# Expert FFN tile loop: the residual split of the transposed activations (`xT_lo`) moved from the vector engine to GpSimd, with a deeper tile load-ahead and a matching drain

A Trainium2 kernel in raw Bass, reviewed for correctness before it was run.

## The reference

~~~python
import numpy as np
import jax
import jax.numpy as jnp
def _softmax(x, axis=-1):
    return jax.nn.softmax(x, axis=axis)
def _gelu(x):
    return jax.nn.gelu(x, approximate=True)
def _silu(x):
    return jax.nn.silu(x)
def _sigmoid(x):
    return jax.nn.sigmoid(x)
def _layernorm(x, axis=-1, eps=1e-05):
    m = jnp.mean(x, axis=axis, keepdims=True)
    v = jnp.var(x, axis=axis, keepdims=True)
    return (x - m) / jnp.sqrt(v + eps)
def _scatter_add(tgt, idx, src, axis=0):
    return tgt.at[idx].add(src)
def _segment_sum(src, seg, n):
    return jax.ops.segment_sum(src, seg, n)
kernel_name = 'mk_xattn_ffn_d1_seqx_r4_75c39f'
def setup_inputs(seed: int=0):
    np.random.seed(seed)
    _w = jnp.asarray
    def _rec_inputs():
        import jax
        import jax.numpy as jnp
        _rk = jax.random.key(seed)
        x = -0.000125 + 0.9999 * jax.random.normal(jax.random.fold_in(_rk, 1), (8, 256, 512), jnp.float32)
        _lenS = 256 - jax.random.randint(jax.random.fold_in(_rk, 7), (8,), 0, max(1, 256 // 4) + 1, jnp.int32)
        _lenS2 = 256 - jax.random.randint(jax.random.fold_in(_rk, 8), (8,), 0, max(1, 256 // 4) + 1, jnp.int32)
        _ctx_2048P = jax.random.normal(jax.random.fold_in(_rk, 11), (8, 16, 512), jnp.float32)
        _ctx_2048c = jax.random.dirichlet(jax.random.fold_in(_rk, 511), 0.3 * jnp.ones((16,), jnp.float32), (8, 256))
        _ctx_2048t = jnp.einsum('bsk,bkd->bsd', _ctx_2048c, _ctx_2048P)
        _ctx_2048t = _ctx_2048t * jax.lax.rsqrt(jnp.mean(jnp.square(_ctx_2048t)) + 1e-12) * 0.953939
        ctx_2048 = -1.52775e-05 + 0.999936 * (_ctx_2048t + 0.3 * jax.random.normal(jax.random.fold_in(_rk, 611), (8, 256, 512), jnp.float32))
        return (x, ctx_2048)
    x, ctx_2048 = _rec_inputs()
    def _L0_xattn_setup():
        import jax, jax.numpy as jnp
        import numpy as np
        B, DIM1, DIM2, LATENT, T = (16, 256, 256, 128, 512)
        LN_EPS = 1e-05
        key = jax.random.key(seed)
        ks = jax.random.split(key, 8)
        def xavier(k, shape):
            fan_out, fan_in = shape
            std = float(np.sqrt(2.0 / (fan_in + fan_out)))
            return jax.random.normal(k, shape, dtype=jnp.float32) * std
        return {'input1': jax.random.normal(ks[0], (B, DIM1, T), dtype=jnp.float32), 'input2': jax.random.normal(ks[1], (B, DIM2, T), dtype=jnp.float32), 'theta_w': xavier(ks[2], (LATENT, DIM2)), 'theta_b': jnp.zeros((LATENT,), jnp.float32), 'phi_w': xavier(ks[3], (LATENT, DIM1)), 'phi_b': jnp.zeros((LATENT,), jnp.float32), 'g_w': xavier(ks[4], (LATENT, DIM1)), 'g_b': jnp.zeros((LATENT,), jnp.float32), 'ln_gamma': jnp.ones((LATENT, T), jnp.float32), 'ln_beta': jnp.zeros((LATENT, T), jnp.float32), 'out_w': xavier(ks[5], (DIM2, LATENT)), 'out_b': jnp.zeros((DIM2,), jnp.float32)}
    _L0_xattn_all = _L0_xattn_setup()
    _L0_xattn_in = {k: v for k, v in _L0_xattn_all.items() if k in ('theta_w', 'theta_b', 'phi_w', 'phi_b', 'g_w', 'g_b', 'ln_gamma', 'ln_beta', 'out_w', 'out_b')}
    del _L0_xattn_all
    def _L0_ffn_setup():
        import jax, jax.numpy as jnp
        import numpy as np
        TOP_K = 8
        NORM_TOPK_PROB = True
        key = jax.random.key(seed)
        k1, k2, k3, k4, k5 = jax.random.split(key, 5)
        B, S, H, E, I = (2, 512, 512, 32, 192)
        scale = 0.02
        return {'x': jax.random.normal(k1, (B, S, H), dtype=jnp.float32), 'gate_w': jax.random.normal(k2, (E, H), dtype=jnp.float32) * scale, 'w_gate': jax.random.normal(k3, (E, H, I), dtype=jnp.float32) * scale, 'w_up': jax.random.normal(k4, (E, H, I), dtype=jnp.float32) * scale, 'w_down': jax.random.normal(k5, (E, I, H), dtype=jnp.float32) * scale}
    _L0_ffn_all = _L0_ffn_setup()
    _L0_ffn_in = {k: v for k, v in _L0_ffn_all.items() if k in ('gate_w', 'w_gate', 'w_up', 'w_down')}
    del _L0_ffn_all
    return {'x': x, 'ctx_2048': ctx_2048, 'L0_xattn_theta_w': _L0_xattn_in['theta_w'], 'L0_xattn_theta_b': _L0_xattn_in['theta_b'], 'L0_xattn_phi_w': _L0_xattn_in['phi_w'], 'L0_xattn_phi_b': _L0_xattn_in['phi_b'], 'L0_xattn_g_w': _L0_xattn_in['g_w'], 'L0_xattn_g_b': _L0_xattn_in['g_b'], 'L0_xattn_ln_gamma': _L0_xattn_in['ln_gamma'], 'L0_xattn_ln_beta': _L0_xattn_in['ln_beta'], 'L0_xattn_out_w': _L0_xattn_in['out_w'], 'L0_xattn_out_b': _L0_xattn_in['out_b'], 'L0_ffn_gate_w': _L0_ffn_in['gate_w'], 'L0_ffn_w_gate': _L0_ffn_in['w_gate'], 'L0_ffn_w_up': _L0_ffn_in['w_up'], 'L0_ffn_w_down': _L0_ffn_in['w_down']}
def reference(x, ctx_2048, L0_xattn_theta_w, L0_xattn_theta_b, L0_xattn_phi_w, L0_xattn_phi_b, L0_xattn_g_w, L0_xattn_g_b, L0_xattn_ln_gamma, L0_xattn_ln_beta, L0_xattn_out_w, L0_xattn_out_b, L0_ffn_gate_w, L0_ffn_w_gate, L0_ffn_w_up, L0_ffn_w_down):
    import jax
    import jax.numpy as jnp
    def _L0_xattn_ref(input1, input2, theta_w, theta_b, phi_w, phi_b, g_w, g_b, ln_gamma, ln_beta, out_w, out_b):
        import jax, jax.numpy as jnp
        import numpy as np
        B, DIM1, DIM2, LATENT, T = (16, 256, 256, 128, 512)
        LN_EPS = 1e-05
        theta_x = jnp.einsum('ld,bdt->btl', theta_w, input2) + theta_b
        phi_x = jnp.einsum('ld,bdt->blt', phi_w, input1) + phi_b[:, None]
        scores = jnp.einsum('btl,bls->bts', theta_x, phi_x)
        p = jax.nn.softmax(scores, axis=-1)
        g_x = jnp.einsum('ld,bdt->btl', g_w, input1) + g_b
        t_x = jnp.einsum('bts,bsl->blt', p, g_x)
        mu = jnp.mean(t_x, axis=(1, 2), keepdims=True)
        var = jnp.var(t_x, axis=(1, 2), keepdims=True)
        h = (t_x - mu) * jax.lax.rsqrt(var + LN_EPS) * ln_gamma + ln_beta
        h = jax.nn.relu(h)
        w_t = jnp.einsum('ol,blt->bot', out_w, h) + out_b[None, :, None]
        return w_t + input2
    def _L0_ffn_ref(x, gate_w, w_gate, w_up, w_down):
        import jax, jax.numpy as jnp
        import numpy as np
        TOP_K = 8
        NORM_TOPK_PROB = True
        B, S, H = x.shape
        E = gate_w.shape[0]
        xt = x.reshape(-1, H)
        T = xt.shape[0]
        router_logits = xt @ gate_w.T
        routing_weights = jax.nn.softmax(router_logits.astype(jnp.float32), axis=-1)
        top_w, top_idx = jax.lax.top_k(routing_weights, TOP_K)
        rows = jnp.arange(T)[:, None]
        full_w = jnp.zeros_like(routing_weights).at[rows, top_idx].set(top_w)
        if NORM_TOPK_PROB:
            denom = jnp.clip(full_w.sum(axis=-1, keepdims=True), 1e-09, None)
            full_w = full_w / denom
        full_w = full_w.astype(x.dtype)
        g = jax.nn.silu(jnp.einsum('th,ehi->eti', xt, w_gate))
        u = jnp.einsum('th,ehi->eti', xt, w_up)
        y = jnp.einsum('eti,eih->eth', g * u, w_down)
        out = jnp.einsum('eth,te->th', y, full_w)
        return out.reshape(B, S, H)
    x = x + _L0_xattn_ref(_layernorm(x, axis=-1), ctx_2048, L0_xattn_theta_w, L0_xattn_theta_b, L0_xattn_phi_w, L0_xattn_phi_b, L0_xattn_g_w, L0_xattn_g_b, L0_xattn_ln_gamma, L0_xattn_ln_beta, L0_xattn_out_w, L0_xattn_out_b)
    x = x + _L0_ffn_ref(_layernorm(x, axis=-1), L0_ffn_gate_w, L0_ffn_w_gate, L0_ffn_w_up, L0_ffn_w_down)
    return x
_drawn_inputs = setup_inputs
def setup_inputs(seed=0):
    import zlib
    import numpy as np
    out = dict(_drawn_inputs(seed))
    spreads = {'L0_xattn_theta_b': (0.0, 0.1),
     'L0_xattn_phi_b': (0.0, 2.0),
     'L0_xattn_g_b': (0.0, 0.1),
     'L0_xattn_ln_gamma': (1.0, 0.2),
     'L0_xattn_ln_beta': (0.0, 0.1),
     'L0_xattn_out_b': (0.0, 0.8)}
    factors = {'L0_ffn_gate_w': 8.0, 'L0_ffn_w_gate': 7.726, 'L0_ffn_w_up': 7.581, 'L0_ffn_w_down': 7.555}
    for name, (base, spread) in spreads.items():
        noise = np.random.default_rng([zlib.crc32(name.encode()), seed]).standard_normal(out[name].shape)
        drawn = base * np.exp(spread * noise) if base else spread * noise
        out[name] = jnp.asarray(drawn.astype(out[name].dtype))
    for name, factor in factors.items():
        out[name] = (out[name] * factor).astype(out[name].dtype)
    return out
~~~

## The kernel before

This version passed the check below.

Parts that the change does not touch are left out, as marked.

~~~python
from contextlib import ExitStack
import concourse.bass as bass
from concourse import mybir
F32 = mybir.dt.float32
ALU = mybir.AluOpType
ACT = mybir.ActivationFunctionType
AX_X = mybir.AxisListType.X
P = 128
EPS = 1e-5
TOPK = 8
LOWEST = -3.0e38
F32R = mybir.dt.float32r
BF16 = mybir.dt.bfloat16
I32 = mybir.dt.int32
def build(nc, x, ctx2, theta_w, theta_b, phi_w, phi_b, g_w, g_b, gamma, beta, out_w, out_b,
          gate_w, w_gate_up, w_down, out):
    NB, D, T = x.shape
    L = theta_w.shape[0]
    E, HC, _, I = w_gate_up.shape
    H, I = HC * P, I // 2
    U = D // P
    NG = NB * U
    TC = T // P
    I2 = I - P
    VARH_AFTER = 2
    WARM, WARM_OUT, WARM_FIRST = 20, 10, 28
    FILL = 3, 2
    LATE = 6
    RAW_AFTER = 2
    assert L == P and H == T
    TOK = NB * D
    REGION = P + TOK
    NT = TOK * TOPK // P + E
    RW = H + E + 1
    LEAST = TOK * TOPK // P
    SLOTS = 8
    G = 32
    LOADS = HC + 1
    assert TOPK == SLOTS and G * HC == P
    NTX = NT + SLOTS
    SPARE = E * REGION
    WCOLS = HC * 2 * I + 2 * H
    GU_END, DA_END = HC * 2 * I, HC * 2 * I + H
# ... lines 44 to 46 left out
    with ExitStack() as es:
        def sb(name, shape, dt=F32):
            return es.enter_context(nc.sbuf_tensor(name, shape, dt))
        def sem(name):
            return es.enter_context(nc.semaphore(name))
        bank = [es.enter_context(nc.psum_tensor(f"bank{i}", [P, 512], F32)) for i in range(8)]
        THETA, PHI, GPROJ, ATT = 4, 5, 6, 7
        OUTP = (PHI, THETA)
        x_all = sb("x_all", [P, NG, T])
        ctx_all = sb("ctx_all", [P, NG, T])
        xnTb = sb("xnTb", [P, U, HC, P])
        token_no = sb("token_no", [P, NG], I32)
        ident = sb("ident", [P, P])
        mean_mat = sb("mean_mat", [P, P])
        projT = sb("projT", [P, 3, U, L])
        outT = sb("outT", [P, D])
        gateT = sb("gateT", [P, HC, E])
        th_b = sb("th_b", [P, 1])
        ph_b = sb("ph_b", [P, 1])
# ... lines 66 to 86 left out
        y_sb = ctx_all[:, 0:4, :]
        xg = x_all[:, 0:SLOTS, :]
        xb = x_all[:, SLOTS:SLOTS + 2, :]
        xw = x_all[:, SLOTS + 2, 0:SLOTS * (E + 1)].rearrange("p (s w) -> p s w", s=SLOTS)
        sil = probT[:, 0:2, 0:I]
        act = probT[:, 2:4, 0:I]
# ... lines 93 to 162 left out
        first_tile = sb("first_tile", [1, NTX], I32)
        tile_token = sb("tile_token", [P, SLOTS], I32)
        w_raw = sb("w_raw", [P, 2, WCOLS])
        w_hi = sb("w_hi", [P, 2, WCOLS], F32R)
        w_lo = sb("w_lo", [P, 2, WCOLS], F32R)
        xT_hi = sb("xT_hi", [P, 2, H], F32R)
        xT_lo = sb("xT_lo", [P, 2, H], F32R)
        aA_hi = sb("aA_hi", [P, 2, P], F32R)
        aA_lo = sb("aA_lo", [P, 2, P], F32R)
        aB = sb("aB", [P, 2, P], F32R)
        x_sorted = nc.dram_tensor("x_sorted", [SPARE + P, RW], F32, kind="Internal").ap()
# ... lines 174 to 183 left out
        turn_cmp_ready turns_ready row_f_ready rows_ready split_found tables_ready
        gate_up_hi gate_up_ready down_hi down_ready xT_ready xT_hi_ready xT_lo_ready gu_done sil_ready act_ready
        actT_done aT_hi_ready aT_lo_ready y_done y_evac dve_passed pool_passed act_passed sp_passed""".split()
        S = {n: sem(n) for n in names}
        xg_loaded = [sem(f"xg_loaded{i}") for i in range(SLOTS)]
        last_scattered = [sem(f"last_scattered{k}") for k in range(TOPK)]
        added = [sem(f"added{i}") for i in range(4)]
# ... lines 191 to 201 left out
        def run_steps(eng, step):
# ... lines 203 to 210 left out
            step(NB + 1, True, False, False, False, False)
        def run_tiles(eng, step):
            turns = load_turns(eng)
            for k in range(SLOTS):
                step(0, k)
            with eng.Fori(1, NT // SLOTS) as eight:
                with eng.If(2 * eight < turns):
                    for k in range(4):
                        step(eight, k)
                with eng.If(2 * eight + 1 < turns):
                    for k in range(4, SLOTS):
                        step(eight, k)
            return turns
        def quarter(eight, k):
            return 2 * eight + k // 4
        def is_before(eight, k, first):
            return type(eight) is int and SLOTS * eight + k < first
        def load_turns(eng):
            return eng.value_load(n_turns[0:1, 0:1], min_val=LEAST // 4, max_val=NT // 4)
        def load_last_turn(eng):
            return eng.value_load(n_turns[0:1, 1:2], min_val=LEAST // 4 - 1, max_val=NT // 4 - 1)
        def wait_added(eng, passed):
# ... lines 233 to 243 left out
        def load_raw(eng, e, s):
            eng.dma_start(w_raw[:, s, 0:GU_END].rearrange("p (c i) -> p c i", c=HC),
                          w_gate_up[bass.ds(e, 1), :, :, :].rearrange("a c p i -> p (a c) i")).then_inc(S["raw_loaded"], 16)
            eng.dma_start(w_raw[:, s, GU_END:WCOLS].rearrange("p (c h) -> p c h", h=H),
                          w_down[bass.ds(e, 1), :, :, :].rearrange("a c p h -> p (a c) h")).then_inc(S["raw_loaded"], 16)
        @block.sync
        def _(sp):
# ... lines 251 to 277 left out
                sp.wait_ge(S["down_ready"], e - 1)
                sp.wait_ge(S["raw_loaded"], 32 * e)
                load_raw(sp, e, e % 2)
            with sp.Fori(NB - 4, NB - 2) as b:
                store_rows(b)
            load_early(2)
            with sp.Fori(NB - 2, NB) as b:
                store_rows(b)
            load_early(3)
            sp.dma_start(out[TOK:TOK + P, :], zero_rows).then_inc(S["rows_stored"], 16)
            sp.wait_ge(S["pad_zeroed"], 32)
            sp.wait_ge(S["rows_ready"], 1)
            sp.wait_ge(S["rows_stored"], 16 * (NB + 1))
            for u in range(U):
                sp.wait_ge(S[f"scattered{u}"], 16 * (TOPK * (NB - 1) - LATE * u))
            row_reg = sp.alloc_register("x_row")
            def load_tile(eight, k):
                n, i = divmod(k, SLOTS)
                sp.reg_load(row_reg, x_row[0:1, bass.ds(SLOTS * eight + k, 1)])
                row = sp.snap(row_reg, min_val=0, max_val=SPARE)
                if is_before(eight, k, TOPK):
                    sp.wait_ge(last_scattered[TOPK - 1 - k], 16 * (U + (TOPK - 1 - k < LATE)))
                else:
                    sp.wait_ge(S["act_ready"], SLOTS * (eight + n - 1) + i + 1)
                rows = x_sorted[bass.ds(row, P), :]
                for g in range(HC):
                    sp.dma_start(xg[G * g:G * g + G, i, :].rearrange("t (b f) -> t b f", b=HC),
                                 rows[:, g * P:(g + 1) * P].rearrange("(b t) f -> t b f", t=G)).then_inc(xg_loaded[i], 16)
                sp.dma_start(xw[:, i, :], rows[:, H:RW]).then_inc(xg_loaded[i], 16)
            for k in range(SLOTS + 2):
                load_tile(0, k)
            sp.wait_ge(S["tables_ready"], 1)
            turns = load_turns(sp)
            with sp.Fori(1, NT // SLOTS) as eight:
                with sp.If(2 * eight < turns):
                    for k in range(2, 6):
                        load_tile(eight, k)
                with sp.If(2 * eight + 1 < turns):
                    for k in range(6, 10):
                        load_tile(eight, k)
            wait_added(sp, "sp_passed")
        @block.gpsimd
        def _(pool):
            pool.memset(ident[:], 0.0).then_inc(S["const_zero"], 1)
            pool.memset(mean_mat[:], 1.0 / P).then_inc(S["const_ready"], 1)
            pool.memset(eps[:], EPS).then_inc(S["const_ready"], 1)
            pool.wait_ge(S["const_zero"], 1)
            pool.affine_select(out=ident[:], in_=ident[:], compare_op=ALU.not_equal, fill=1.0, base=0,
                               pattern=[[-1, P]], channel_multiplier=1).then_inc(S["const_ready"], 1)
            pool.memset(ones_b[:], 1.0).then_inc(S["const_ready"], 1)
            pool.memset(mask_sum[:], 0.0).then_inc(S["const_ready"], 1)
            pool.memset(zero_b[:], 0.0).then_inc(S["const_ready"], 1)
            pool.memset(dve_needs[:, 0:1, :], 0)
            pool.memset(pad_rows[:], 0.0).then_inc(S["const_zero"], 1)
            pool.iota(token_no[:], [[P, NG]], base=0, channel_multiplier=1).then_inc(S["consts_i"], 1)
            pool.wait_ge(S["const_zero"], 2)
            pool.iota(pad_rows[:, RW - 1:RW].bitcast(I32), [[0, 1]], base=TOK, channel_multiplier=1).then_inc(S["const_ready"], 1)
            pool.iota(rowbase_i[:], [[REGION, E]], base=P, channel_multiplier=0).then_inc(S["consts_i"], 1)
            pool.iota(tile_no_i[:], [[1, NTX]], base=0, channel_multiplier=0).then_inc(S["consts_i"], 1)
            pool.wait_ge(S["const_ready"], 7)
            pool.wait_ge(S["consts_i"], 3)
            pool.affine_select(out=tri[:], in_=ones_b[:], compare_op=ALU.is_gt, fill=0.0, base=0,
                               pattern=[[1, P]], channel_multiplier=-1).then_inc(S["consts_f"], 1)
            pool.affine_select(out=tri_incl[:], in_=ones_b[0:E, 0:E], compare_op=ALU.is_ge, fill=0.0, base=0,
                               pattern=[[1, E]], channel_multiplier=-1).then_inc(S["consts_f"], 1)
            pool.tensor_copy(rowbase[:], rowbase_i[:]).then_inc(S["consts_f"], 1)
            pool.tensor_copy(tile_no[:], tile_no_i[:]).then_inc(S["consts_f"], 1)
            def scatter_column(rows, to, u, k, done):
                pool.indirect_dma_start(out=x_sorted, out_offset=bass.IndirectOffsetOnAxis(ap=to[:, u, k:k + 1], axis=0),
                                        in_=rows[:, u, :], in_offset=None).then_inc(done, 16)
            def scatter(b, u, lo, hi):
                if lo == 0:
                    wait_apart(pool, "pool_passed", (S[f"slots_ready{u}"], b + 1), (S[f"xn2_kept{u}"], b + 1))
                for k in range(lo, hi):
                    scatter_column(xn2_kept, slots, u, k, S[f"scattered{u}"])
            def step(b, old, prev, cur, nxt, nxt2):
                if old:
                    scatter(b - 2, 0, 0, TOPK)
                    scatter(b - 2, 1, 0, TOPK)
            with pool.Fori(2, NB - 2) as b:
                step(b, True, True, True, True, True)
            step(NB - 2, True, True, True, True, False)
            step(NB - 1, True, True, True, False, False)
            scatter(NB - 2, 0, 0, TOPK)
            wait_apart(pool, "pool_passed", (S["slots_ready1"], NB - 1), (S["xn2_kept1"], NB - 1))
            for k in reversed(range(LATE, TOPK)):
                scatter_column(xn2_kept, slots, 1, k, S["scattered1"])
            for k in reversed(range(TOPK)):
                if k < LATE:
                    scatter_column(xn2_kept, slots, 1, k, last_scattered[k])
                for u in range(U):
                    if k == TOPK - 1:
                        wait_apart(pool, "pool_passed", (S[f"slots_ready{u}"], NB), (S[f"xn2_kept{u}"], NB))
                    scatter_column(last_rows, last_slots, u, k, last_scattered[k])
            pool.wait_ge(S["tables_ready"], 1)
            pool.wait_ge(S["rows_stored"], 16 * (NB + 1))
            first_reg = pool.alloc_register("first")
            def add_tile(eight, k):
                j, i = SLOTS * eight + k, k % 4
                pool.reg_load(first_reg, first_tile[0:1, bass.ds(j, 1)])
                with pool.If(pool.snap(first_reg, min_val=0, max_val=1) > 0):
                    wait_apart(pool, "pool_passed", *((added[n], 16 * quarter(eight, k) + 16 * (n < i)) for n in range(4)))
                wait_apart(pool, "pool_passed", (S["y_evac"], j + 1))
                pool.indirect_dma_start(out=out, out_offset=bass.IndirectOffsetOnAxis(ap=tile_token[:, k:k + 1], axis=0),
                                        in_=y_sb[:, i, :], in_offset=None, compute_op=ALU.add).then_inc(added[i], 16)
            run_tiles(pool, add_tile)
        @block.scalar
        def _(act_e):
            act_e.dma_start(raw_proj[:, 0, :], theta_w).then_inc(S["proj_loaded"], 16)
            act_e.dma_start(raw_proj[:, 1, :], phi_w).then_inc(S["proj_loaded"], 16)
            act_e.dma_start(raw_proj[:, 2, :], g_w).then_inc(S["proj_loaded"], 16)
            act_e.dma_start(raw_out, out_w.rearrange("(u p) l -> p u l", p=P)).then_inc(S["outw_loaded"], 16)
            act_e.dma_start(raw_gate, gate_w).then_inc(S["gatew_loaded"], 16)
            act_e.dma_start(th_b[:], theta_b.rearrange("(l a) -> l a", a=1)).then_inc(S["vec_loaded"], 16)
            act_e.dma_start(ph_b[:], phi_b.rearrange("(l a) -> l a", a=1)).then_inc(S["vec_loaded"], 16)
            act_e.dma_start(gb_row[:], g_b.rearrange("(a l) -> a l", a=1).to_broadcast([P, L])).then_inc(S["vec_loaded"], 16)
            with nc.allow_non_contiguous_dma(reason="256 biases, once"):
                act_e.dma_start(o_b[:], out_b.rearrange("(u p) -> p u", p=P)).then_inc(S["vec_loaded"], 16)
            act_e.dma_start(gam[:], gamma).then_inc(S["vec_loaded"], 16)
            act_e.dma_start(bet[:], beta).then_inc(S["vec_loaded"], 16)
            act_e.wait_ge(S["const_ready"], 7)
            act_e.preload_act_table_set("natural_log_exp_and_others")
            act_e.activation(act_table[:, 0:1], eps[:], ACT.Exp)
            act_e.wait_ge(S["vec_loaded"], 16 * 6)
            def evac_theta(b):
                act_e.wait_ge(S["theta_done"], b + 1)
                act_e.activation(thX[:], bank[THETA][:], ACT.Identity, bias=th_b[:]).then_inc(S["theta_ready"], 1)
            def guess_rstd(n, lo, hi, *ready):
                for name, count in ready:
                    act_e.wait_ge(S[name], count)
                act_e.activation(ln12[:, lo:hi], var12[:, lo:hi], ACT.Ln).then_inc(S["ln_done"], 1)
                act_e.wait_ge(S["ln_done"], n)
                act_e.activation(guess12[:, lo:hi], ln12[:, lo:hi], ACT.Exp, scale=-0.5).then_inc(S["guess_ready"], 1)
            def guess_rstdh(n):
                act_e.wait_ge(S["varh_ready"], n)
# ... lines 413 to 425 left out
            def step(b, old, prev, cur, nxt, nxt2):
# ... lines 427 to 467 left out
                if prev:
                    for u in range(U):
                        act_e.wait_ge(S["xnT_done"], U * b - U + u + 1)
                        wait(act_e, "logits_done", U * b - U)
                        act_e.activation(xnTb[:, u, :, :], bank[2 + u][:].rearrange("p (c t) -> p c t", c=HC), ACT.Copy).then_inc(S["xnT_ready"], 1)
                    if not old:
                        split_gate_up_hi(1, 1)
# ... lines 475 to 487 left out
            def load_coming_raw(regs):
                e, h = split_at(act_e, regs)
                with act_e.If(e > 1):
                    with act_e.If(e < E - 2):
                        wait_apart(act_e, "act_passed", (S["gate_up_ready"], e + 1), (S["down_ready"], e + 1), (S["raw_loaded"], 32 * e + 64))
                        act_e.reg_alu(coming_reg, regs[1], 2, ALU.add)
                        load_raw(act_e, act_e.snap(coming_reg, min_val=0, max_val=E - 1), h)
            def xT_hi_part(j, s):
                act_e.wait_ge(S["xT_ready"], j + 1)
                act_e.activation(xT_hi[:, s, :], xb[:, s, :], ACT.Copy).then_inc(S["xT_hi_ready"], 1)
            def split_act_hi(j, o):
                act_e.wait_ge(S["actT_done"], j + 1)
                act_e.activation(aA_hi[:, o, :], bank[4 + o][:, 0:P], ACT.Copy)
                act_e.activation(aB[0:I2, o, :], bank[4 + o][0:I2, P:2 * P], ACT.Copy).then_inc(S["aT_hi_ready"], 1)
            def evac_y(j, i, used):
                act_e.wait_ge(S["y_done"], j + 1)
                if used is not None:
                    act_e.wait_ge(added[i], used)
                act_e.activation(y_sb[:, i, :], bank[6 + i % 2][:], ACT.Copy).then_inc(S["y_evac"], 1)
            def ffn(eight, k):
                j = SLOTS * eight + k
                s, o = k % 2, 1 - k % 2
                act_e.reg_load([split_reg[k % 4][0], split_reg[k % 4][2]], act_needs[0:1, bass.ds(j, 1), :].rearrange("p a b -> p (a b)"))
                act_e.wait_ge(S["gu_done"], j + 1)
                act_e.activation(sil[:, s, :], bank[2 + s][:, 0:I], ACT.Silu).then_inc(S["sil_ready"], 1)
                xT_hi_part(j + 2, s)
                if not is_before(eight, k, 1):
                    split_act_hi(j - 1, o)
                if not is_before(eight, k, 2):
                    evac_y(j - 2, (k - 2) % 4, None if is_before(eight, k, 6) else 16 * quarter(eight, k - 6) + 16)
                if not is_before(eight, k, RAW_AFTER):
                    load_coming_raw(split_reg[(k - RAW_AFTER) % 4])
                if not is_before(eight, k, 1):
                    e, h = split_at(act_e, split_reg[(k - 1) % 4])
                    with act_e.If(e > 0):
                        split_down_hi(e, h)
                e, h = split_at(act_e, split_reg[k % 4])
                with act_e.If(e > 0):
                    split_gate_up_hi(e, h)
            for k in range(2):
                xT_hi_part(k, k)
            act_e.wait_ge(S["tables_ready"], 1)
            run_tiles(act_e, ffn)
            last = load_last_turn(act_e)
            split_act_hi(4 * last + 3, 1)
            evac_y(4 * last + 2, 2, 16 * last)
            evac_y(4 * last + 3, 3, 16 * last)
            act_e.wait_ge(S["raw_loaded"], 32 * E)
        @block.vector
        def _(dve):
            def keep_weights():
                for k in range(3):
                    dve.wait_ge(S["wT_done"], k + 1)
                    dve.tensor_copy(projT[:, k, :, :], bank[k][:, 0:U * L].rearrange("p (u l) -> p u l", u=U)).then_inc(S["wT_ready"], 1)
                dve.wait_ge(S["wT_done"], 5)
                dve.tensor_copy(outT[:], bank[3][:, 0:D]).then_inc(S["wT_ready"], 1)
                dve.tensor_copy(gateT[:], bank[4][:, 0:HC * E].rearrange("p (c e) -> p c e", c=HC)).then_inc(S["wT_ready"], 1)
                dve.wait_ge(S["consts_f"], 4)
            def rows_of(tensor, g):
                return tensor[:, bass.ds(g, 1), :].rearrange("p a t -> p (a t)")
            def row_stats(b):
                wait_apart(dve, "dve_passed", (S["batch_loaded"], 32 * b + 32))
                for u in range(U):
                    m = dve.bn_stats(bn1[:, u, :], rows_of(x_all, U * b + u))
                m.then_inc(S["bn1_done"], 1)
                wait_apart(dve, "dve_passed", (S["bn1_done"], b + 1))
                for u in range(U):
                    m = dve.bn_aggr(mv1[:, u, :], bn1[:, u, :])
                m.then_inc(S["mv1_ready"], 1)
                dve.wait_ge(S["mv1_ready"], b + 1)
                dve.tensor_scalar(var1, mv1[:, :, 1], EPS, None, ALU.add).then_inc(S["var1_ready"], 1)
            def make_slots(b, u):
                rows, to = (last_rows, last_slots) if is_last(b) else (xn2_kept, slots)
                if not is_last(b):
# ... lines 562 to 581 left out
            def normalise_input(b):
                dve.wait_ge(S["rstd_ready"], b + 1)
                wait(dve, "g_done", b)
                for u in range(U):
                    m = dve.tensor_scalar(xn1[:, u, :], rows_of(x_all, U * b + u),
                                          mv1[:, u, 0:1], rstd1[:, u:u + 1], ALU.subtract, ALU.mult)
                m.then_inc(S["xn1_ready"], 1)
            def output_variance(b):
                dve.wait_ge(S["mm2_done"], b)
                dve.tensor_scalar(varh[:], bank[GPROJ][:, 0:1], EPS, None, ALU.add).then_inc(S["varh_ready"], 1)
            def normalise_output(b):
                dve.wait_ge(S["mu_ready"], b)
                dve.scalar_tensor_tensor(hA[:], bank[ATT][:], mu[:], gam[:], ALU.subtract, ALU.mult).then_inc(S["hA_ready"], 1)
                refine_rstdh(b)
                dve.wait_ge(S["hA_ready"], b)
# ... lines 597 to 599 left out
            def split_down_lo(e, h):
                wait_apart(dve, "dve_passed", (S["down_hi"], e + 1))
                dve.tensor_tensor(split_cols(w_lo, h, GU_END, WCOLS), split_cols(w_raw, h, GU_END, WCOLS),
                                  split_cols(w_hi, h, GU_END, WCOLS).bitcast(F32), ALU.subtract).then_inc(S["down_ready"], 1)
            def split_gate_up_lo(e, h):
                wait_apart(dve, "dve_passed", (S["gate_up_hi"], e + 1))
                dve.tensor_tensor(split_cols(w_lo, h, 0, GU_END), split_cols(w_raw, h, 0, GU_END),
                                  split_cols(w_hi, h, 0, GU_END).bitcast(F32), ALU.subtract).then_inc(S["gate_up_ready"], 1)
            def step(b, old, prev, cur, nxt, nxt2):
                if nxt and not cur:
# ... lines 610 to 687 left out
                if prev:
                    dve.wait_ge(S["rstd_ready"], b + 3)
                    for u in range(U):
                        wait(dve, f"xn2_kept{u}", b - 1)
                        dve.tensor_scalar(xn2[:, u, :], rows_of(x_all, U * b - U + u), mv2[:, u, 0:1], rstd2[:, u:u + 1],
                                          ALU.subtract, ALU.mult).then_inc(S["xn2_ready"], 1)
                if cur:
                    wait_apart(dve, "dve_passed", (S["pv_done"], b + 1))
# ... lines 696 to 704 left out
                if cur:
# ... lines 706 to 708 left out
                    dve.wait_ge(S["mu_ready"], b + 1)
                    dve.tensor_tensor(dmu[:], mvO[:, 0:1], mu[:], ALU.subtract).then_inc(S["dmu_ready"], 1)
                    dve.wait_ge(S["dmu_ready"], b + 1)
                    dve.scalar_tensor_tensor(vO[:], dmu[:], dmu[:], mvO[:, 1:2], ALU.mult, ALU.add).then_inc(S["v_ready"], 1)
                if nxt2:
                    normalise_input(b + 2)
                if prev:
# ... lines 716 to 721 left out
                    wait(dve, "ez_ready", b - 1)
                    dve.tensor_tensor(zl[:], lg, top8[:, :, 0:1].to_broadcast([P, U, E]), ALU.subtract).then_inc(S["zl_ready"], 1)
                    for u in range(U):
                        m = dve.match_replace(repl[:, u, :], top8[:, u, :], lg[:, u, :], LOWEST)
# ... lines 726 to 737 left out
            dve.wait_ge(S["n_tile_ready"], 1)
            dve.scalar_tensor_tensor(n_pad[:], n_tile[:], float(P), n_col[:], ALU.mult, ALU.subtract)
            dve.wait_ge(S["cum_done"], 1)
            dve.tensor_copy(cum_col[:], bank[2][0:E, 0:1]).then_inc(S["cum_ready"], 1)
            dve.wait_ge(S["cum_ready"], 1)
            dve.tensor_tensor(cum_before[:], cum_col[:], n_tile[:], ALU.subtract).then_inc(S["cum_ready"], 1)
            dve.tensor_scalar(past[:], tile_no[:], cum_col[:], None, ALU.is_ge).then_inc(S["past_ready"], 1)
            dve.wait_ge(S["cum_ready"], 2)
            dve.tensor_scalar(begun[:], tile_no[:], cum_before[:], None, ALU.is_ge).then_inc(S["past_ready"], 1)
            dve.wait_ge(S["past_ready"], 2)
            dve.tensor_tensor(owned[:], begun[:], past[:], ALU.subtract).then_inc(S["past_ready"], 1)
            dve.tensor_copy(cum_all[:], bank[3][0:1, 0:E]).then_inc(S["cum_ready"], 1)
            dve.wait_ge(S["cum_ready"], 3)
# ... lines 751 to 758 left out
            dve.tensor_scalar(owner_row, bank[4][0:1, 0:NTX], float(REGION), float(P), ALU.mult, ALU.add).then_inc(S["owner_ready"], 1)
            dve.tensor_tensor(tile_in, tile_no[0:1, :], bank[5][0:1, 0:NTX], ALU.subtract).then_inc(S["owner_ready"], 1)
            dve.wait_ge(S["owner_ready"], 3)
            dve.tensor_scalar(expert_of[:], owner, float(E - 1), None, ALU.min).then_inc(S["owner_ready"], 1)
            dve.scalar_tensor_tensor(row_f, tile_in, float(P), owner_row, ALU.mult, ALU.add).then_inc(S["row_f_ready"], 1)
            dve.wait_ge(S["row_f_ready"], 1)
            dve.tensor_tensor(row_f, row_f, bank[7][0:1, 0:NTX], ALU.subtract).then_inc(S["row_f_ready"], 1)
            dve.wait_ge(S["owner_ready"], 4)
            dve.wait_ge(S["row_f_ready"], 2)
            dve.tensor_scalar(x_row[:], row_f, float(SPARE), None, ALU.min).then_inc(S["rows_ready"], 1)
            dve.tensor_scalar(tile_needs[:, :, 0], owner, float(E - 1), 1.0, ALU.min, ALU.add)
            dve.tensor_scalar(tile_needs[:, :, 1], expert_of[:], 1, None, ALU.bitwise_and).then_inc(S["rows_ready"], 1)
            dve.tensor_scalar(is_middle, owner, 1.0, None, ALU.is_ge).then_inc(S["split_found"], 1)
            dve.tensor_scalar(is_first, tile_in, 0.0, None, ALU.is_equal).then_inc(S["split_found"], 1)
            dve.wait_ge(S["split_found"], 2)
            dve.scalar_tensor_tensor(first_tile[:], owner, float(E), is_first, ALU.is_ge, ALU.max)
            dve.tensor_tensor(is_first, is_first, is_middle, ALU.mult).then_inc(S["split_found"], 1)
            dve.wait_ge(S["split_found"], 3)
            dve.tensor_scalar(is_middle, owner, float(E - 1), None, ALU.is_lt).then_inc(S["split_found"], 1)
            dve.wait_ge(S["split_found"], 4)
            dve.tensor_tensor(is_first, is_first, is_middle, ALU.mult).then_inc(S["split_found"], 1)
            dve.wait_ge(S["split_found"], 5)
            dve.scalar_tensor_tensor(next_f, owner, 1.0, is_first, ALU.add, ALU.mult).then_inc(S["split_found"], 1)
            dve.wait_ge(S["split_found"], 6)
            dve.tensor_copy(next_expert[:], next_f).then_inc(S["split_found"], 1)
            dve.tensor_copy(act_needs[:, :, 0], next_f)
            dve.tensor_copy(dve_needs[:, 1:NTX, 1], next_f[:, 0:NTX - 1])
            dve.tensor_copy(dve_needs[:, :, 0], expert_of[:])
            dve.wait_ge(S["split_found"], 7)
            dve.tensor_scalar(dve_needs[:, 1:NTX, 2], next_expert[:, 0:NTX - 1], 1, None, ALU.bitwise_and)
            dve.tensor_scalar(act_needs[:, :, 1], next_expert[:], 1, None, ALU.bitwise_and).then_inc(S["tables_ready"], 1)
            def transpose_x(eight, k):
                n, i = divmod(k, SLOTS)
                if not is_before(eight, k, 2):
                    dve.wait_ge(S["xT_lo_ready"], SLOTS * eight + k - 1)
                dve.wait_ge(xg_loaded[i], 16 * LOADS * (eight + n + 1))
                dve.transpose(xb[:, i % 2, :].rearrange("p (c b t) -> p b c t", c=HC, b=HC), xg[:, i, :]).then_inc(S["xT_ready"], 1)
            def xT_lo_part(j, s):
                dve.wait_ge(S["xT_hi_ready"], j + 1)
                dve.tensor_tensor(xT_lo[:, s, :], xb[:, s, :], xT_hi[:, s, :].bitcast(F32), ALU.subtract).then_inc(S["xT_lo_ready"], 1)
            split_reg = split_registers(dve)
            expert_reg = dve.alloc_register("expert")
            def split_act_lo(j, o):
                dve.wait_ge(S["aT_hi_ready"], j + 1)
                dve.tensor_tensor(aA_lo[:, o, :], bank[4 + o][:, 0:P], aA_hi[:, o, :].bitcast(F32), ALU.subtract)
                dve.tensor_tensor(aB[I2:2 * I2, o, :], bank[4 + o][0:I2, P:2 * P], aB[0:I2, o, :].bitcast(F32), ALU.subtract).then_inc(S["aT_lo_ready"], 1)
            def ffn(eight, k):
                j = SLOTS * eight + k
                s, o = k % 2, 1 - k % 2
                transpose_x(eight, k + 2)
                dve.reg_load([expert_reg, split_reg[o][0], split_reg[o][2]], dve_needs[0:1, bass.ds(j, 1), :].rearrange("p a b -> p (a b)"))
                e = dve.snap(expert_reg, min_val=0, max_val=E - 1)
                if not is_before(eight, k, 1):
                    split_e, split_h = split_at(dve, split_reg[s])
                    with dve.If(split_e > 0):
                        split_down_lo(split_e, split_h)
                split_e, split_h = split_at(dve, split_reg[o])
                with dve.If(split_e > 0):
                    split_gate_up_lo(split_e, split_h)
                if not is_before(eight, k, SLOTS):
                    dve.wait_ge(added[k % 4], 16 * (quarter(eight, k) - 1))
                dve.tensor_copy(tile_token[:, k:k + 1], xw[:, k, E:E + 1].bitcast(I32))
                dve.wait_ge(S["sil_ready"], j + 1)
                dve.scalar_tensor_tensor(act[:, s, :], sil[:, s, :], xw[:, k, bass.ds(e, 1)], bank[2 + s][:, I:2 * I],
                                         ALU.mult, ALU.mult).then_inc(S["act_ready"], 1)
                xT_lo_part(j + 2, s)
                if not is_before(eight, k, 1):
                    split_act_lo(j - 1, o)
            transpose_x(0, 0)
            xT_lo_part(0, 0)
            transpose_x(0, 1)
            xT_lo_part(1, 1)
            dve.wait_ge(S["tables_ready"], 1)
            run_tiles(dve, ffn)
            split_act_lo(4 * load_last_turn(dve) + 3, 1)
        @block.tensor
        def _(pe):
            pe.wait_ge(S["const_ready"], 7)
            for _ in range(12):
                pe.matmul(bank[7][:, 0:P], ident[:], mean_mat[:], start=True, stop=True)
            pe.wait_ge(S["consts_f"], 4)
            pe.wait_ge(S["proj_loaded"], 48)
            for k in range(3):
                for u in range(U):
                    m = pe.transpose(bank[k][:, u * L:(u + 1) * L], raw_proj[:, k, u * P:(u + 1) * P], ident[:])
                m.then_inc(S["wT_done"], 1)
            pe.wait_ge(S["outw_loaded"], 16)
            for u in range(U):
                m = pe.transpose(bank[3][:, u * P:(u + 1) * P], raw_out[:, u, :], ident[:])
            m.then_inc(S["wT_done"], 1)
            pe.wait_ge(S["gatew_loaded"], 16)
            for c in range(HC):
                m = pe.transpose(bank[4][:, c * E:(c + 1) * E], raw_gate[:, c * P:(c + 1) * P], ident[0:E, 0:E])
            m.then_inc(S["wT_done"], 1)
            pe.wait_ge(S["wT_ready"], 5)
            def keep_clock(n):
                for _ in range(n):
                    pe.matmul(bank[GPROJ][:, T // 2:T], w_hi[:, 0, 0:P], w_hi[:, 0, 0:T // 2], start=True, stop=True)
            def fill(n):
                for _ in range(n):
                    pe.matmul(bank[0][:], zero_b[:, 0:P], zero_b[:], start=True, stop=True)
            def theta(b):
                pe.wait_ge(S["batch_loaded"], 32 * b + 32)
                for u in range(U):
# ... lines 863 to 865 left out
            def step(b, old, prev, cur, nxt, nxt2):
# ... lines 867 to 946 left out
                if prev:
# ... lines 948 to 951 left out
                    for u in range(U):
                        pe.wait_ge(S["xn2_ready"], U * b - U + u + 1)
                        for c in range(HC):
                            m = pe.transpose(bank[2 + u][:, c * P:(c + 1) * P], xn2[:, u, c * P:(c + 1) * P], ident[:])
                        m.then_inc(S["xnT_done"], 1)
# ... lines 957 to 961 left out
                if prev:
                    for u in range(U):
                        pe.wait_ge(S["xnT_ready"], U * b - U + u + 1)
                        for c in range(HC):
                            m = pe.matmul(bank[THETA][:, u * E:(u + 1) * E], xnTb[:, u, c, :],
                                          gateT[:, c, :], start=(c == 0), stop=(c == HC - 1))
                        m.then_inc(S["logits_done"], 1)
            run_steps(pe, step)
# ... lines 970 to 988 left out
            def down(j, i, first):
# ... lines 990 to 1003 left out
                pe.matmul(out_y, aB[:, s, :], part(w_hi, DA_END, WCOLS), start=False, stop=True).then_inc(S["y_done"], 1)
            def ffn(eight, k):
                j = SLOTS * eight + k
                s, o, i = k % 2, 1 - k % 2, k % 4
                pe.reg_load([found_reg, half_reg[i]], tile_needs[0:1, bass.ds(j, 1), :].rearrange("p a b -> p (a b)"))
# ... lines 1009 to 1012 left out
                pe.wait_ge(S["gate_up_ready"], experts)
                pe.wait_ge(S["xT_hi_ready"], begun)
                out_gu = bank[2 + s][:, 0:2 * I]
                def gate_up(w, c):
                    return w[:, bass.ds(h, 1), c * 2 * I:(c + 1) * 2 * I].rearrange("p a i -> p (a i)")
                for c in range(HC):
                    pe.matmul(out_gu, xT_hi[:, s, c * P:(c + 1) * P], gate_up(w_hi, c), start=(c == 0), stop=False)
                    pe.matmul(out_gu, xT_hi[:, s, c * P:(c + 1) * P], gate_up(w_lo, c), start=False, stop=False)
                pe.wait_ge(S["xT_lo_ready"], begun)
                for c in range(HC):
                    m = pe.matmul(out_gu, xT_lo[:, s, c * P:(c + 1) * P], gate_up(w_hi, c), start=False, stop=(c == HC - 1))
                m.then_inc(S["gu_done"], 1)
                if not is_before(eight, k, 1):
                    transpose_act(j - 1, o)
                if not is_before(eight, k, 2):
                    down(j - 2, (k - 2) % 4, is_before(eight, k, 4))
            run_tiles(pe, ffn)
            last = load_last_turn(pe)
            transpose_act(4 * last + 3, 1)
            down(4 * last + 2, 2, False)
            down(4 * last + 3, 3, False)
_INS = ['x', 'ctx_2048', 'L0_xattn_theta_w', 'L0_xattn_theta_b', 'L0_xattn_phi_w', 'L0_xattn_phi_b', 'L0_xattn_g_w', 'L0_xattn_g_b',
        'L0_xattn_ln_gamma', 'L0_xattn_ln_beta', 'L0_xattn_out_w', 'L0_xattn_out_b', 'L0_ffn_gate_w', 'w_gate_up', 'w_down']
_TOKENS, _H = 8 * 256, 512
_OUTS = [((_TOKENS + P, _H), 'float32')]
def kernel(**inputs):
# ... lines 1039 to 1045 left out
    down = inputs['L0_ffn_w_down']
    last = down[:, P:, :]
    inputs = dict(inputs,
                  w_gate_up=_np.concatenate([by_chunk(inputs['L0_ffn_w_gate']), by_chunk(inputs['L0_ffn_w_up'])], axis=3),
                  w_down=_np.stack([down[:, :P, :], _np.concatenate([last, last], axis=1)], axis=1))
    nc = _bacc.Bacc("TRN2", target_bir_lowering=False, num_devices=1)
    arrays, args = {}, []
    for name in _INS:
        a = _np.ascontiguousarray(inputs[name])
        arrays[f"in_{name}_dram"] = a
        args.append(nc.dram_tensor(f"in_{name}_dram", a.shape, _mybir.dt.from_np(a.dtype), kind="ExternalInput").ap())
    for i, (shape, dtype) in enumerate(_OUTS):
        dt = _mybir.dt.from_np(_np.dtype(dtype))
        args.append(nc.dram_tensor(f"out_{i}_dram", shape, dt, kind="ExternalOutput").ap())
# ... lines 1060 to 1064 left out
~~~

## The change

The vector engine is loaded in the expert FFN loop, so the subtraction that forms `xT_lo = xb - xT_hi` moves to GpSimd, which otherwise mostly issues the output adds. GpSimd runs this split four tiles ahead of the tile whose rows it adds, so an output add that waits for `y_evac` does not hold up the next gate/up product. SP loads four tiles ahead instead of two to match. Two surplus transposes on the vector engine and two surplus `xT_hi` copies on the scalar engine at the end feed the last two GpSimd splits.

~~~diff
--- before.py
+++ after.py
@@ -303,18 +303,18 @@
                 for g in range(HC):
                     sp.dma_start(xg[G * g:G * g + G, i, :].rearrange("t (b f) -> t b f", b=HC),
                                  rows[:, g * P:(g + 1) * P].rearrange("(b t) f -> t b f", t=G)).then_inc(xg_loaded[i], 16)
                 sp.dma_start(xw[:, i, :], rows[:, H:RW]).then_inc(xg_loaded[i], 16)
-            for k in range(SLOTS + 2):
+            for k in range(SLOTS + 4):
                 load_tile(0, k)
             sp.wait_ge(S["tables_ready"], 1)
             turns = load_turns(sp)
             with sp.Fori(1, NT // SLOTS) as eight:
                 with sp.If(2 * eight < turns):
-                    for k in range(2, 6):
+                    for k in range(4, 8):
                         load_tile(eight, k)
                 with sp.If(2 * eight + 1 < turns):
-                    for k in range(6, 10):
+                    for k in range(8, 12):
                         load_tile(eight, k)
             wait_added(sp, "sp_passed")
         @block.gpsimd
         def _(pool):
@@ -371,17 +371,25 @@
                     scatter_column(last_rows, last_slots, u, k, last_scattered[k])
             pool.wait_ge(S["tables_ready"], 1)
             pool.wait_ge(S["rows_stored"], 16 * (NB + 1))
             first_reg = pool.alloc_register("first")
+            def xT_lo_part(j, s):
+                pool.wait_ge(S["xT_hi_ready"], j + 1)
+                pool.tensor_tensor(xT_lo[:, s, :], xb[:, s, :], xT_hi[:, s, :].bitcast(F32), ALU.subtract).then_inc(S["xT_lo_ready"], 1)
             def add_tile(eight, k):
                 j, i = SLOTS * eight + k, k % 4
                 pool.reg_load(first_reg, first_tile[0:1, bass.ds(j, 1)])
                 with pool.If(pool.snap(first_reg, min_val=0, max_val=1) > 0):
                     wait_apart(pool, "pool_passed", *((added[n], 16 * quarter(eight, k) + 16 * (n < i)) for n in range(4)))
                 wait_apart(pool, "pool_passed", (S["y_evac"], j + 1))
                 pool.indirect_dma_start(out=out, out_offset=bass.IndirectOffsetOnAxis(ap=tile_token[:, k:k + 1], axis=0),
                                         in_=y_sb[:, i, :], in_offset=None, compute_op=ALU.add).then_inc(added[i], 16)
-            run_tiles(pool, add_tile)
+            def ffn(eight, k):
+                xT_lo_part(SLOTS * eight + k + 4, k % 2)
+                add_tile(eight, k)
+            for k in range(4):
+                xT_lo_part(k, k % 2)
+            run_tiles(pool, ffn)
         @block.scalar
         def _(act_e):
             act_e.dma_start(raw_proj[:, 0, :], theta_w).then_inc(S["proj_loaded"], 16)
             act_e.dma_start(raw_proj[:, 1, :], phi_w).then_inc(S["proj_loaded"], 16)
@@ -528,8 +536,10 @@
                 xT_hi_part(k, k)
             act_e.wait_ge(S["tables_ready"], 1)
             run_tiles(act_e, ffn)
             last = load_last_turn(act_e)
+            for k in range(2):
+                xT_hi_part(4 * last + 6 + k, k)
             split_act_hi(4 * last + 3, 1)
             evac_y(4 * last + 2, 2, 16 * last)
             evac_y(4 * last + 3, 3, 16 * last)
             act_e.wait_ge(S["raw_loaded"], 32 * E)
@@ -792,11 +802,8 @@
                 if not is_before(eight, k, 2):
                     dve.wait_ge(S["xT_lo_ready"], SLOTS * eight + k - 1)
                 dve.wait_ge(xg_loaded[i], 16 * LOADS * (eight + n + 1))
                 dve.transpose(xb[:, i % 2, :].rearrange("p (c b t) -> p b c t", c=HC, b=HC), xg[:, i, :]).then_inc(S["xT_ready"], 1)
-            def xT_lo_part(j, s):
-                dve.wait_ge(S["xT_hi_ready"], j + 1)
-                dve.tensor_tensor(xT_lo[:, s, :], xb[:, s, :], xT_hi[:, s, :].bitcast(F32), ALU.subtract).then_inc(S["xT_lo_ready"], 1)
             split_reg = split_registers(dve)
             expert_reg = dve.alloc_register("expert")
             def split_act_lo(j, o):
                 dve.wait_ge(S["aT_hi_ready"], j + 1)
@@ -820,18 +827,21 @@
                 dve.tensor_copy(tile_token[:, k:k + 1], xw[:, k, E:E + 1].bitcast(I32))
                 dve.wait_ge(S["sil_ready"], j + 1)
                 dve.scalar_tensor_tensor(act[:, s, :], sil[:, s, :], xw[:, k, bass.ds(e, 1)], bank[2 + s][:, I:2 * I],
                                          ALU.mult, ALU.mult).then_inc(S["act_ready"], 1)
-                xT_lo_part(j + 2, s)
                 if not is_before(eight, k, 1):
                     split_act_lo(j - 1, o)
             transpose_x(0, 0)
-            xT_lo_part(0, 0)
             transpose_x(0, 1)
-            xT_lo_part(1, 1)
             dve.wait_ge(S["tables_ready"], 1)
             run_tiles(dve, ffn)
-            split_act_lo(4 * load_last_turn(dve) + 3, 1)
+            last = load_last_turn(dve)
+            split_act_lo(4 * last + 3, 1)
+            dve.wait_ge(S["xT_lo_ready"], 4 * last + 6)
+            for i in range(SLOTS):
+                dve.wait_ge(xg_loaded[i], 16 * LOADS * ((4 * last + 7 + SLOTS - i) // SLOTS))
+            for k in range(2):
+                dve.transpose(xb[:, k, :].rearrange("p (c b t) -> p b c t", c=HC, b=HC), xg[:, k, :]).then_inc(S["xT_ready"], 1)
         @block.tensor
         def _(pe):
             pe.wait_ge(S["const_ready"], 7)
             for _ in range(12):
~~~

## The check

The check is the build for the chip, then a run in the instruction-level simulator with its race detector on. The run must end, and the outputs must be finite and agree with the reference within bounds. The ways it can end:

A. it passes
B. a data race: two accesses to the same memory (SBUF, PSUM or DRAM) that nothing orders, a PSUM bank conflict among them
C. a semaphore race: a wait that different increments can meet, or an increment or clear that is not ordered with a wait and can change what the wait sees
D. deadlock or hang: instructions wait on each other for ever, whether the build finds the cycle, the simulator stops, or the run times out
E. NaN or inf turns up in an output or on the way
F. wrong values: finite, but they differ from the reference by more than the check allows
G. a read of memory that was never written or still holds another tile's data, or an access out of bounds
H. the build refuses the kernel: no space, an operand or instruction that the hardware rules do not allow, or a check of the builder such as low-precision accumulation
I. the chip stops the program with an error

## The review, before the run

Let N = 4*turns = 4*last + 4 be the number of tiles run. N is between 128 and 160.

**Totals.**
- SP loads 12 tiles, then 4 per later turn, which is N+4 (0..N+3). `x_row` has NTX = 168 entries, so the largest index, 163, is in range.
- GpSimd makes 4 + N = N+4 splits.
- The vector engine makes 2 transposes before its loop, N in it and 2 afterwards. The scalar engine makes 2 + N copies and 2 afterwards.
- The totals agree, so the order at the tail decides.

**Steady-state buffers.**
- `xb`: `transpose_x(t)` waits for `xT_lo_ready >= t-1`, so split t-2 has read the slot. That split waited for `xT_hi_ready`, so the scalar copy has read it too. Safe.
- `xT_hi`: copy t waits for `xT_ready >= t+1`, which follows split t-2. `gu_done` covers the PE read. Safe.
- `xT_lo`: GpSimd writes tile t after `xT_hi_ready >= t+1`. The scalar engine reaches that copy only after `gu_done >= t-1`, so PE has finished reading tile t-2. Safe.
- `xg`/`xw`: tile t+8 loads after `act_ready >= t+1`. That implies `sil_ready`, `gu_done` and the earlier transpose, so removing the split from the vector engine loses no order. Only one tile's five DMAs per `xg_loaded[i]` are in flight.
- GpSimd touches only SBUF here. The dtypes and shapes of the subtraction are unchanged.

**Steady-state progress.** Split j+4 needs the scalar copy in `ffn(j+2)`. `add_tile(j)` needs `evac_y(j)`, which comes later in the same scalar step. The scalar wait on `added` reaches back to tile j-6 and the vector wait to tile j-8. Neither closes a cycle.

**The drain, which deserves the least trust.** After `run_tiles` the scalar engine runs, in this order:

`xT_hi_part(4 * last + 6 + k, k)` for k = 0, 1
`split_act_hi(4 * last + 3, 1)`

The first call waits for `xT_ready >= 4*last + 7`, which is N+3. When the vector loop ends, `xT_ready` stands at 2 + N = 4*last + 6, one short. Only the two new transposes at the end of the vector program can raise it.

The vector engine runs, in this order:

`split_act_lo(4 * last + 3, 1)`
`dve.wait_ge(S["xT_lo_ready"], 4 * last + 6)`
the `xg_loaded` waits, then the two transposes

`split_act_lo` waits for `aT_hi_ready >= 4*last + 4` = N. In the loop the scalar engine calls `split_act_hi(j-1, o)` for j = 1..N-1, so the count stands at N-1. The Nth increment comes from the tail `split_act_hi`, queued behind `xT_hi_part`.

So the scalar engine waits for a transpose queued behind the vector engine's wait, and the vector engine waits for an increment queued behind the scalar engine's wait. Both programs are in order, and no other visible code increments either semaphore. GpSimd then stops in `ffn(N-2)`, whose split needs `xT_hi_ready >= N+3`. PE's final `down` lacks tile N-1's activations, and SP never finishes `wait_added`. The number of turns does not matter.

With numbers: at turns = 32, `last` = 31. The scalar engine needs `xT_ready` 131 and sees 130. The vector engine needs `aT_hi_ready` 128 and sees 127.

Calling `split_act_hi` before the two surplus copies would break the cycle. Moving the vector transposes ahead of `split_act_lo` would also break it.

**Other tail checks.** The vector `xT_lo_ready` wait, N+2, correctly frees both `xb` slots. `(4 * last + 7 + SLOTS - i) // SLOTS` is the exact number of loads per slot. Reading slots 0 and 1 for the surplus transposes is harmless, because no product uses tiles N+2 and N+3.

**Remaining doubts.** Floor division on a register value and an F32R output from GpSimd might be refused at build. No finite wrong value is visible before the stall.

A 2%, B 2%, C 1%, D 90%, E 0.5%, F 0.5%, G 0.5%, H 3%, I 0.5%

Forecast: D.

## The result

The version deadlocked.

~~~text
DeadlockException: Deadlock detected!
simulate(): machine quiescent with 9 timeline(s) still parked — deadlock:
  core 0 I-1595: parked on SemWait { wait: SyncWait { sync_type: semaphore, id: 204, ant_name: Some("xT_hi_ready"), wait_mode: sem_ge_reg, wait_value: None, wait_reg: Some("Pool_tmp_1592") }, receive_overhead_ns: 35 }
  core 0 I-3788: parked on SemWait { wait: SyncWait { sync_type: semaphore, id: 203, ant_name: Some("xT_ready"), wait_mode: sem_ge_reg, wait_value: None, wait_reg: Some("Activation_tmp_3785") }, receive_overhead_ns: 8 }
  core 0 I-3790: parked on DeviceAcquire { device: Engine { engine: Activation, component: WAIT_STAGE }, role: OTHER, parts: DeviceParts { mask: 65535, mode: 0 } }
  core 0 I-5830: parked on SemWait { wait: SyncWait { sync_type: semaphore, id: 210, ant_name: Some("aT_hi_ready"), wait_mode: sem_ge_reg, wait_value: None, wait_reg: Some("DVE_tmp_5827") }, receive_overhead_ns: 7 }
  core 0 I-5831: parked on DeviceAcquire { device: Engine { engine: DVE, component: WAIT_STAGE }, role: OTHER, parts: DeviceParts { mask: 65535, mode: 0 } }
  core 0 I-5833: parked on DeviceAcquire { device: Engine { engine: DVE, component: WAIT_STAGE }, role: OTHER, parts: DeviceParts { mask: 65535, mode: 0 } }
  core 0 I-8022: parked on SemWait { wait: SyncWait { sync_type: semaphore, id: 211, ant_name: Some("aT_lo_ready"), wait_mode: sem_ge_reg, wait_value: None, wait_reg: Some("PE_tmp_7976") }, receive_overhead_ns: 12 }
  core 0 I-8205: parked on DeviceAcquire { device: Engine { engine: Pool, component: WAIT_STAGE }, role: OTHER, parts: DeviceParts { mask: 65535, mode: 0 } }
  core 0 I-879: parked on SemWait { wait: SyncWait { sync_type: semaphore, id: 236, ant_name: Some("added2"), wait_mode: sem_ge_reg, wait_value: None, wait_reg: Some("SP_tmp_872") }, receive_overhead_ns: 0 }
  Core 0: DVE waits for ACT, ACT waits for DVE.
  The program has branches, so an instruction said to be still to come may never run.
  Core 0: DVE is stuck at I-5830 (TensorTensor, kernel.py:810): aT_hi_ready (Sem210) is 143 and must be >= 144. ACT I-3797 (Activation, kernel.py:509) would add 1, but comes 5 instructions after I-3788, where ACT is stuck.
  Core 0: ACT is stuck at I-3788 (Activation, kernel.py:505): xT_ready (Sem203) is 146 and must be >= 147. DVE I-5891 (StreamTranspose, kernel.py:843) would add 1, but comes 11 instructions after I-5830, where DVE is stuck; 1 more instruction would add to it.
[cut]
~~~

## The repair

A later version passed the same check. Against the failing version:

~~~diff
--- before.py
+++ after.py
@@ -531,21 +531,21 @@
                         split_down_hi(e, h)
                 e, h = split_at(act_e, split_reg[k % 4])
                 with act_e.If(e > 0):
                     split_gate_up_hi(e, h)
             for k in range(2):
                 xT_hi_part(k, k)
             act_e.wait_ge(S["tables_ready"], 1)
             run_tiles(act_e, ffn)
             last = load_last_turn(act_e)
+            split_act_hi(4 * last + 3, 1)
             for k in range(2):
                 xT_hi_part(4 * last + 6 + k, k)
-            split_act_hi(4 * last + 3, 1)
             evac_y(4 * last + 2, 2, 16 * last)
             evac_y(4 * last + 3, 3, 16 * last)
             act_e.wait_ge(S["raw_loaded"], 32 * E)
         @block.vector
         def _(dve):
             def keep_weights():
                 for k in range(3):
                     dve.wait_ge(S["wT_done"], k + 1)
                     dve.tensor_copy(projT[:, k, :, :], bank[k][:, 0:U * L].rearrange("p (u l) -> p u l", u=U)).then_inc(S["wT_ready"], 1)
~~~

## Why

**The cause.** The change adds drain work at the end of two programs in opposite orders.

In the scalar engine's tail the code order is:

`xT_hi_part(4 * last + 6 + k, k)` for k = 0 and 1, then
`split_act_hi(4 * last + 3, 1)`

In the vector engine's tail the code order is:

`split_act_lo(4 * last + 3, 1)`, then
`dve.wait_ge(S["xT_lo_ready"], 4 * last + 6)`, the `xg_loaded` waits, and two `dve.transpose` calls.

The scalar engine's first wait, inside `xT_hi_part`, is for the first surplus transpose, which stands after `split_act_lo` on the vector engine. The vector engine's first wait, inside `split_act_lo`, is for the last increment of `aT_hi_ready`. That increment stands after `xT_hi_part` on the scalar engine. Each engine runs its program in order, so neither gets further.

**The numbers.** The tool says `aT_hi_ready` "is 143 and must be >= 144". With `4*last + 4 = 144`, `last` is 35 and the run has N = 144 tiles.
- `aT_hi_ready`: the loop calls `split_act_hi(j - 1, o)` for j = 1 to 143, which gives 143. The missing one is in the tail.
- `xT_ready`: two transposes before the loop and 144 inside it give 146. `xT_hi_part(146, 0)` waits for 147, as the tool prints.

**The other parked engines.** `xT_hi_ready` has reached 2 + 144 = 146. By count GpSimd stops in `ffn` for tile 142, whose split of tile 146 needs 147. Its adds for tiles 142 and 143 are therefore not issued. This fits SP being parked on `added2`, since 142 % 4 = 2. `aT_lo_ready` stands at 143, so PE lacks the activations of tile 143. For these three the tool prints register names rather than values, and the code of `down` and `wait_added` is left out. Their place is therefore counted, not printed.

**Why the loop itself runs.** Inside `ffn` both engines keep one order. The vector engine does `transpose_x` before `split_act_lo`, and the scalar engine does `xT_hi_part` before `split_act_hi`. The scalar tail keeps that order; the vector tail reverses it.

**The repair.** It moves one line: `split_act_hi(4 * last + 3, 1)` now stands before the two `xT_hi_part` calls. Its input is the PE transpose of tile 143's activations, which needs no surplus tile in the visible code. `aT_hi_ready` then reaches 144 and `split_act_lo` runs. The `xT_lo_ready` wait for 146 is met by 4 + 142 splits (those in `ffn` for tiles 0 to 141), and the transposes raise `xT_ready` to 148. The two scalar copies, the last two GpSimd splits, `evac_y` and the final adds follow. This cures the cycle; no wait was weakened or removed.

The rest of the change stayed as it was in the version that passed: the GpSimd split four tiles ahead, the deeper SP loads, the vector tail and its floor division on `last`. None of those lines had to change, though the vector tail's order is one half of the cycle and the four-tile lead is what makes the surplus copies necessary.

**Not settled.** Moving the two vector transposes, together with the `xT_lo_ready` and `xg_loaded` waits in front of them, ahead of `split_act_lo` should also break the cycle; that was not run. Nothing shown tells whether the move to GpSimd saves time.

## On a chip

The chip would hang as well: the two waits are ordinary semaphore waits in in-order programs, and neither increment can ever be issued. The Trainium skill's page "Debugging Trainium Hangs" lists an unsatisfiable set of semaphore waits among the causes of kernel hangs, which end in a timeout; no chip run is shown.

## The review in hindsight

The forecast and the cause were right. The deciding step was to leave the totals, which agree at N+4 loads, splits, transposes and copies, and to write out the two tails line by line. The review then compared each first wait with the count left by the loop: N+2 against N+3 for `xT_ready`, and N-1 against N for `aT_hi_ready`. The run shows the same shortfalls at N = 144, where the review's example used 128. Its first suggested cure, `split_act_hi` before the surplus copies, is the repair that passed.

Its two doubts about the build are closed by the runs: the failing version reached the simulator. The repaired version keeps the GpSimd subtraction into `xT_lo` and the floor division, and it passed.

One thing could have made the finding quicker. The loop bodies of the two engines already show an order that works, and the vector tail departs from it.

## What to carry to other kernels

When a software pipeline gets a drain stage, matching totals of increments and waits do not prove progress. List the tail of every engine in code order, and for each wait, from the first on, find the increment that meets it and what stands before that increment. Where two engines hand work to each other through two semaphores, keep the same relative order of the two hand-offs in both tails as in the loop body, or put first, in both tails, the work that needs no drain tile; then check the waits again in the new order.
